# A change to a kernel

A Trainium2 kernel in raw Bass. Each change is traced through the code before it is run; then its result is given, and at the end why.

## The inputs

From the reference program:

~~~python
kernel_name = 'mk_seq_preln_d4_jaxref_r8_ba65c3'
~~~

The reference program's inputs, by name, type and shape:

~~~text
L0_attn_query: float32 [8, 512, 128]
L0_attn_Wq: float32 [128, 128]
L0_attn_bq: float32 [128]
L0_attn_Wk: float32 [128, 128]
L0_attn_bk: float32 [128]
L0_attn_Wv: float32 [128, 128]
L0_attn_bv: float32 [128]
L0_attn_Wo: float32 [128, 128]
L0_attn_bo: float32 [128]
L0_attn_temperature: float32 []
L0_attn_landmark_idx: int32 [64]
L0_ffn_w_gate_w: float32 [128, 8]
L0_ffn_w_gate_b: float32 [8]
L0_ffn_W1: float32 [8, 128, 32]
L0_ffn_b1: float32 [8, 32]
L0_ffn_W2: float32 [8, 32, 128]
L0_ffn_b2: float32 [8, 128]
L1_attn_w_qkv: float32 [128, 192]
L1_attn_w_o: float32 [128, 128]
L1_ffn_Ws1: float32 [128, 512]
L1_ffn_bs1: float32 [512]
L1_ffn_Ws2: float32 [256, 128]
L1_ffn_bs2: float32 [128]
L1_ffn_We1: float32 [12, 128, 768]
L1_ffn_be1: float32 [12, 768]
L1_ffn_We2: float32 [12, 384, 128]
L1_ffn_be2: float32 [12, 128]
L1_ffn_Wr: float32 [128, 12]
L1_ffn_br: float32 [12]
L2_attn_W_in: float32 [128, 384]
L2_attn_W_ctrl: float32 [128, 136]
L2_attn_b_ctrl: float32 [136]
L2_attn_w_q: float32 [128, 1, 4]
L2_attn_w_k: float32 [128, 1, 4]
L2_attn_w_v: float32 [128, 1, 4]
L2_attn_W_out: float32 [128, 128]
L2_attn_b_out: float32 [128]
L2_attn_ramp_logit: float32 [128]
L2_ffn_router_w: float32 [8, 128]
L2_ffn_wg: float32 [8, 128, 512]
L2_ffn_wu: float32 [8, 128, 512]
L2_ffn_wd: float32 [8, 512, 128]
L3_attn_Wqkv: float32 [128, 384]
L3_attn_Wout: float32 [128, 128]
L3_ffn_router_weight: float32 [8, 128]
L3_ffn_router_bias: float32 [8]
L3_ffn_gate_up_proj: float32 [8, 512, 128]
L3_ffn_gate_up_proj_bias: float32 [8, 512]
L3_ffn_down_proj: float32 [8, 128, 256]
L3_ffn_down_proj_bias: float32 [8, 128]
~~~

## The kernel

This version passes the check below. Parts that the changes do not touch are left out, as marked.

~~~python
from contextlib import ExitStack
import numpy as np
import concourse.bass as bass
from concourse import mybir
F32 = mybir.dt.float32
I32 = mybir.dt.int32
U32 = mybir.dt.uint32
BF16 = mybir.dt.bfloat16
ALU = mybir.AluOpType
ACT = mybir.ActivationFunctionType
AX = mybir.AxisListType
P = 128
D = 128
BATCH, SEQ = 8, 512
N = BATCH * SEQ
TILES = N // P
BLK = 512
NBLK = N // BLK
# ... lines 19 to 22 left out
class Core:
    def __init__(self, nc, ctx):
# ... lines 25 to 27 left out
        self.ident = self.sb("ident", [P, P])
# ... lines 29 to 32 left out
        self.table_filled = nc.alloc_semaphore("table_filled")
    def sb(self, name, shape, dt=F32, ctx=None):
        return (ctx or self.ctx).enter_context(self.nc.sbuf_tensor(name, shape, dt))
# ... lines 36 to 45 left out
    def dram(self, name, shape, dt=F32):
        return self.nc.dram_tensor(name, shape, dt, kind="Internal").ap()
# ... lines 48 to 64 left out
def layernorm(core, name, xn_all=None, combined=None):
    nc = core.nc
    var_ready, rstd_ready = core.sem(name + "_var_ready"), core.sem(name + "_rstd_ready")
    xn_ready, turned = core.sem(name + "_xn_ready"), core.sem(name + "_turned")
    copied = core.sem(name + "_copied")
    with ExitStack() as ctx:
# ... lines 71 to 80 left out
        turn = core.ps(name + "_turn", [P, 2, BLK], ctx=ctx)
# ... lines 82 to 135 left out
        def _(act):
# ... lines 137 to 140 left out
            for b in range(NBLK):
# ... lines 142 to 144 left out
                for t in range(TPB):
                    last = act.activation(xn[:, b % ring, t, :], core.x[:, TPB * b + t, :], ACT.Identity,
                                          scale=rstd[:, b % 2, t:t + 1], bias=shift[:, b % 2, t:t + 1])
# ... lines 148 to 151 left out
def add_back(core, name, yT):
    nc = core.nc
    turned, added = core.sem(name + "_turned"), core.sem(name + "_added")
    with ExitStack() as ctx:
        turn = core.ps(name + "_turn", [P, 4, TPB, P], ctx=ctx)
# ... lines 157 to 172 left out
def route(core, name, w_in, b_in, wts, E, K, mode, tau=1.0):
    nc = core.nc
    loaded, logits_ready, biased = core.sem(name + "_loaded"), core.sem(name + "_logits"), core.sem(name + "_biased")
    turned, const_ready = core.sem(name + "_turned"), core.sem(name + "_const")
    shifted, exped = core.sem(name + "_shifted"), core.sem(name + "_exped")
    with ExitStack() as ctx:
        sb = lambda n, s, dt=F32: core.sb(name + "_" + n, s, dt, ctx)
# ... lines 180 to 186 left out
        ps_t = core.ps(name + "_ps_t", [P, 512], ctx=ctx)
# ... lines 188 to 201 left out
        def _(pe):
# ... lines 203 to 212 left out
            last.then_inc(turned, 1)
        @block.scalar
        def _(act):
            act.wait_ge(shifted, 1)
            act.activation(probs[:, :, :], shift[:, :, :], ACT.Exp, scale=1.0 / tau).then_inc(exped, 1)
        @block.vector
        def _(dve):
# ... lines 220 to 224 left out
            dve.wait_ge(turned, 1)
# ... lines 226 to 284 left out
def keep_best(core, name, wts, keep, group_in, before_in, bits_in, per_batch, times_weight):
    nc = core.nc
    E, HALF, PASSES, J = 8, 2, 16, 3
    ncol = HALF if per_batch else 1
    loaded, turned, rows_ready = core.sem(name + "_loaded"), core.sem(name + "_turned"), core.sem(name + "_rows")
    counted, summed = core.sem(name + "_counted"), core.sem(name + "_summed")
    tallied, spread = core.sem(name + "_tallied"), core.sem(name + "_spread")
    chosen, back = core.sem(name + "_chosen"), core.sem(name + "_back")
    with ExitStack() as ctx:
        sb = lambda n, s, dt=F32: core.sb(name + "_" + n, s, dt, ctx)
        group, before = sb("group", [P, P]), sb("before", [P, P])
        bits = sb("bits", [P, PASSES, J], I32)
        rows, gt, eq, incl = (sb(n, [P, HALF, P]) for n in ("rows", "gt", "eq", "incl"))
# ... lines 298 to 317 left out
        def _(pe):
            for h in range(HALF):
                last = pe.transpose(ps_r[:, h, :], flat[:, h * P:(h + 1) * P], core.ident[:, :])
            last.then_inc(turned, 1)
            pe.wait_ge(loaded, 48)
            for i in range(PASSES):
                pe.wait_ge(counted, i + 1)
                pe.matmul(ps_c[:, 0:ncol * J], group[:, :], cnt[:, :, :].rearrange("p c j -> p (c j)"),
                          start=True, stop=True).then_inc(summed, 1)
# ... lines 327 to 340 left out
        def _(dve):
            dve.memset(thr[:, :], 0.0)
            dve.memset(zeros[:, :], 0.0)
            dve.wait_ge(turned, 1)
# ... lines 345 to 349 left out
            def next_bits(i):
# ... lines 351 to 359 left out
                dve.wait_ge(summed, i + 1)
# ... lines 361 to 397 left out
def weight_rows(core, name, wts, E, rows_sb, rows_dram):
    nc = core.nc
    turned, copied, saved = core.sem(name + "_turned"), core.sem(name + "_copied"), core.sem(name + "_saved")
    with ExitStack() as ctx:
        turn = core.ps(name + "_turn", [P, 4, BLK], ctx=ctx)
        block = ctx.enter_context(nc.Block())
        @block.tensor
        def _(pe):
            for b in range(NBLK):
                if b >= 4:
                    pe.wait_ge(copied, b - 3)
                for t in range(TPB):
                    last = pe.transpose(turn[0:E, b % 4, t * P:(t + 1) * P], wts[:, b * TPB + t, :], core.ident[:, :])
                last.then_inc(turned, 1)
        @block.vector
        def _(dve):
            for b in range(NBLK):
                dve.wait_ge(turned, b + 1)
                dve.tensor_copy(rows_sb[0:E, b * BLK:(b + 1) * BLK], turn[0:E, b % 4, :]).then_inc(copied, 1)
        @block.sync
        def _(sp):
            if rows_dram is not None:
# ... lines 420 to 469 stand in the diff
                pe.matmul(ps_g[:, s % 2, :], w1[:, e, c, :], xb, start=True, stop=True).then_inc(S["g_ready"], 1)
                if s >= 2:
# ... lines 472 to 586 stand in the diff
    loaded, up_ready, gelu_done = core.sem(name + "_loaded"), core.sem(name + "_up_ready"), core.sem(name + "_gelu_done")
    act_done, y_ready, added = core.sem(name + "_act_done"), core.sem(name + "_y_ready"), core.sem(name + "_added")
    with ExitStack() as ctx:
        sb = lambda n, s, dt=F32: core.sb(name + "_" + n, s, dt, ctx)
        w1, w2, b1, b2 = sb("w1", [P, C, P]), sb("w2", [P, C, D]), sb("b1", [P, C]), sb("b2", [E, D])
        spread = sb("spread", [P, C, N])
        gelu, act_out = sb("gelu", [P, C, 2, BLK]), sb("act", [P, C, 2, BLK])
        ps_h = core.ps(name + "_ps_h", [P, C, 2, BLK], ctx=ctx)
        ps_y = core.ps(name + "_ps_y", [P, 2, TPB, D], ctx=ctx)
        block = ctx.enter_context(nc.Block())
        @block.sync
        def _(sp):
            sp.dma_start(w1[:, :, :], w1_in).then_inc(loaded, 16)
            sp.dma_start(w2[:, :, :], w2_in).then_inc(loaded, 16)
            sp.dma_start(b1[:, :], b1_in).then_inc(loaded, 16)
            sp.dma_start(b2[:, :], b2_in).then_inc(loaded, 16)
            for e in range(E):
                at = SUB * (e % 4)
                sp.dma_start(spread[at:at + SUB, e // 4, :], rows_dram[e:e + 1, :].to_broadcast([SUB, N]))\
# ... lines 606 to 608 left out
        def _(pe):
            pe.wait_ge(loaded, ALL)
            def down(b):
                pe.wait_ge(act_done, C * (b + 1))
                if b >= 2:
                    pe.wait_ge(added, b - 1)
                for t in range(TPB):
                    cut = slice(t * P, (t + 1) * P)
                    for c in range(C):
                        pe.matmul(ps_y[:, b % 2, t, :], act_out[:, c, b % 2, cut], w2[:, c, :],
                                  start=(c == 0), stop=False)
                    last = pe.matmul(ps_y[:, b % 2, t, :], rows[0:E, b * BLK + t * P:b * BLK + (t + 1) * P], b2[:, :],
                                     start=False, stop=True)
                last.then_inc(y_ready, 1)
            for b in range(NBLK):
                if b >= 2:
                    pe.wait_ge(gelu_done, C * (b - 1))
                for c in range(C):
                    pe.matmul(ps_h[:, c, b % 2, :], w1[:, c, :], core.xT[:, b * BLK:(b + 1) * BLK],
# ... lines 628 to 630 left out
            down(NBLK - 1)
        @block.scalar
        def _(act):
            for b in range(NBLK):
                for c in range(C):
                    act.wait_ge(up_ready, C * b + c + 1)
                    if b >= 2:
                        act.wait_ge(act_done, C * (b - 2) + c + 1)
                    act.activation(gelu[:, c, b % 2, :], ps_h[:, c, b % 2, :], ACT.Gelu, bias=b1[:, c:c + 1])\
                       .then_inc(gelu_done, 1)
        @block.vector
        def _(dve):
            dve.wait_ge(loaded, ALL)
            def add(b):
                dve.wait_ge(y_ready, b + 1)
                xb = core.x[:, b * TPB:(b + 1) * TPB, :]
                dve.tensor_tensor(xb, xb, ps_y[:, b % 2, :, :], ALU.add).then_inc(added, 1)
            for b in range(NBLK):
                for c in range(C):
                    dve.wait_ge(gelu_done, C * b + c + 1)
                    if b >= 2:
                        dve.wait_ge(y_ready, b - 1)
                    dve.tensor_tensor(act_out[:, c, b % 2, :], gelu[:, c, b % 2, :],
                                      spread[:, c, b * BLK:(b + 1) * BLK], ALU.mult).then_inc(act_done, 1)
                if b >= 1:
                    add(b - 1)
            add(NBLK - 1)
def layer0_ffn(core, A):
    layernorm(core, "l0f_ln")
    with ExitStack() as ctx:
        wts = core.sb("l0f_wts", [P, TILES, 8], ctx=ctx)
        rows = core.sb("l0f_rows", [P, N], ctx=ctx)
        rows_dram = core.dram("l0f_rows_dram", [8, N])
# ... lines 664 to 672 left out
def rope_attention(core, name, wqkv_in, wo_in, tables_in, masks_in, identb_in):
    nc = core.nc
    G, KV, PARTS = HEADS // 4, 4, 3
# ... lines 676 to 679 left out
    S = {n: core.sem(f"{name}_{n}") for n in (
        "loaded", "const_ready", "x_var", "xn_ready", "rotated", "split", "scores", "exp_done", "pv_done", "o_copied",
        "work_ready", "work_taken")}
# ... lines 683 to 690 left out
        for at in sorted(ORDER[s]):
            WORK[ORDER[s][at]] = len(WORK)
    with ExitStack() as ctx:
        sb = lambda n, s, dt=F32: core.sb(name + "_" + n, s, dt, ctx)
# ... lines 695 to 716 left out
        rows = lambda par, n: slice(64 * par, 64 * par + n)
        steps = range(-3, BATCH + 1)
        turned = ps_w[:, :, :].rearrange("p a c -> p (a c)").bitcast(BF16)
# ... lines 720 to 734 left out
        def _(sp):
            for dst, src in ((wqkv[:, :], wqkv_in), (table[:, :, :], tables_in), (identb[:, :], identb_in),
                             (masks[:, :, :], masks_in), (wo[:, :], wo_in)):
                sp.dma_start(dst, src).then_inc(S["loaded"], 16)
# ... lines 739 to 748 left out
        def _(pe):
            pe.wait_ge(S["loaded"], LOADED)
            def scores(b, g, u, par):
# ... lines 752 to 763 left out
                for half in range(2):
                    cut = slice(0, P) if half else slice(0, 64)
                    src = masks[rows(par, 64), 4 + half, cut]
                    src = src.rearrange("p (o c) -> p o c", o=1).to_broadcast([64, 1 if u < 2 else 2, cut.stop])
# ... lines 768 to 792 left out
            def work(what, b, g=0):
# ... lines 794 to 805 left out
                if what == "t":
                    pe.wait_ge(S["split"], b + 1)
# ... lines 808 to 850 left out
        def _(dve):
# ... lines 852 to 858 left out
            def take_projections(b):
                dve.wait_ge(S["work_ready"], WORK["p", b, 0] + 1)
                src = ps_w[:, :, :].rearrange("p a (t c) -> p (a t) c", t=2)
# ... lines 862 to 964 left out
            for s in steps:
                for g in range(G):
                    for u in range(5):
                        at = 5 * g + u
                        done = s * G + g - 2
# ... lines 970 to 1002 left out
        def _(pool):
# ... lines 1004 to 1020 left out
            def split(b):
                pool.wait_ge(S["rotated"], b + 1)
                if b >= 1:
                    pool.wait_ge(S["work_ready"], WORK["t", b - 1, 0] + 1)
                by_tile = lambda a: (a[:, 0:QN].rearrange("p (t c) -> p t c", t=TPB),
                                     a[:, QN:QN + KN].rearrange("p (t c) -> p t c", t=TPB))
                srcs, left = by_tile(rot), by_tile(rest)
                part = lambda n: (q_part[:, n, :, :], k_part[:, :, n, :])
                for out, a in zip(part(0), srcs):
                    pool.tensor_copy(out, a)
                pool.drain()
                for out, a, p in zip(left, srcs, part(0)):
                    pool.tensor_tensor(out, a, p, ALU.subtract)
                pool.drain()
                for out, a in zip(part(1), left):
                    pool.tensor_copy(out, a)
                pool.drain()
                for out, a, p in zip(part(2), left, part(1)):
                    last = pool.tensor_tensor(out, a, p, ALU.subtract)
                last.then_inc(S["split"], 1)
# ... lines 1041 to 1047 left out
def alibi_attention(core, name, table_rows, wqkv_in, wo_in, q_rows_in, k_rows_in, masks_in, identb_in):
    nc = core.nc
    G, PAIRS = HEADS // 4, HEADS // 2
    PARTS = 3
    SCALE = float(1.0 / np.sqrt(np.float32(HD)))
    S = {n: core.sem(f"{name}_{n}") for n in (
        "loaded", "const_ready", "combined", "x_var", "xn_ready", "q_split", "k_split", "first_scores", "max_taken", "half_max", "max_split",
        "scores", "exp_done", "pv_done", "o_copied", "work_ready", "work_taken")}
# ... lines 1056 to 1065 left out
        for at in sorted(ORDER[s]):
            WORK[ORDER[s][at]] = len(WORK)
    with ExitStack() as ctx:
        sb = lambda n, s, dt=F32: core.sb(name + "_" + n, s, dt, ctx)
# ... lines 1070 to 1091 left out
        rows = lambda par, n: slice(64 * par, 64 * par + n)
# ... lines 1093 to 1135 left out
        def _(pe):
# ... lines 1137 to 1154 left out
            def diagonal(blocks, par, second, n, done):
                for half in range(2):
                    cut = slice(64, P) if half and not second else slice(0, 64) if second and not half else slice(0, P)
                    src = masks[rows(par, 64), 2 + 2 * second + half, cut]
# ... lines 1159 to 1395 left out
            def split(what, b, n):
                k = "qk".index(what)
                src, r = qk[:, k, :], rest[:, k, :]
                if n == 0:
                    pool.wait_ge(S["work_taken"], WORK[what, b, 0] + 1)
                    if b >= 1:
                        stacked = (q_stacked if what == "q" else k_stacked)[(b - 1) % 3]
                        pool.wait_ge(stacked, 192 * ((b - 1) // 3 + 1))
                    pool.tensor_copy(part[:, k, 0, :], src)
                    pool.drain()
                if n == 1:
                    pool.tensor_tensor(r, src, part[:, k, 0, :], ALU.subtract)
                    pool.drain()
                if n == 2:
                    pool.tensor_copy(part[:, k, 1, :], r)
                    pool.drain()
                if n == 3:
                    pool.tensor_tensor(part[:, k, 2, :], r, part[:, k, 1, :], ALU.subtract)\
                        .then_inc(S["q_split" if what == "q" else "k_split"], 1)
# ... lines 1415 to 1471 left out
RHS = HD + 1
# ... lines 1473 to 1484 left out
        self.scale = core.sb("l0a_scale", [P, 1], F32, ctx)
# ... lines 1486 to 1491 left out
        self.scaled, self.outer_done, self.taken = (core.sem("l0a_" + n) for n in ("scaled", "outer_done", "taken"))
# ... lines 1493 to 1510 left out
        before = store.bands_done
# ... lines 1512 to 1540 left out
    S = {n: core.sem(f"{name}_{n}") for n in (
        "idx_loaded", "loaded", "const_ready", "scale_ready", "rows_ready", "rows_loaded", "l_var", "l_rstd", "l_norm",
        "parts_ready", "x6l_ready", "l6_ready", "kland_turned", "land_turned", "sq_turned", "kland_copied",
        "land_copied", "sq_copied", "w_ready", "w_clamped", "w_exped", "x_var", "xn_ready",
        "k_split", "q_split", "sq_split", "k_written", "q_written", "ones_written", "dist_ready", "relu_done",
        "phi_ready", "phi_used", "z_ready", "z_taken", "rhs_loaded", "work_ready", "work_taken", "m_turned",
# ... lines 1547 to 1560 left out
        sb = lambda n, s, dt=F32: core.sb(name + "_" + n, s, dt, ctx)
# ... lines 1562 to 1697 left out
            def split(what, b):
                which = "qk".index(what)
                src = qk[:, which, :]
                pool.wait_ge(S["work_taken"], WORK[what, b] + 1)
                if b:
                    pool.wait_ge(S[what + "_written"], 16 * b)
                pool.tensor_copy(part[:, which, 0, :], src)
                pool.drain()
                pool.tensor_tensor(rest[:, :], src, part[:, which, 0, :], ALU.subtract)
                pool.drain()
                pool.tensor_copy(part[:, which, 1, :], rest[:, :])
                pool.drain()
                pool.tensor_tensor(part[:, which, 2, :], rest[:, :], part[:, which, 1, :], ALU.subtract)\
                    .then_inc(S[what + "_split"], 1)
                pool.drain()
# ... lines 1713 to 2086 left out
    S = {n: core.sem(f"{name}_{n}") for n in (
        "loaded", "const_ready", "column_ready", "d_stepped", "p_stepped", "d_solved", "p_solved",
        "y_turned", "y_placed", "dist_ready", "relu_done", "phi_ready", "used", "o_copied", "o_turned", "o_normed",
        "a_turned", "a_copied", "y_ready", "x_added")}
# ... lines 2091 to 2094 left out
        sb = lambda n, s, dt=F32: core.sb(name + "_" + n, s, dt, ctx)
# ... lines 2096 to 2240 left out
            def weigh(i):
                act.wait_ge(S["dist_ready"], i + 1)
                if SLOTS <= i and i % 4 == 0:
                    act.wait_ge(phi_saved[(i - SLOTS) // 4], 64)
                act.activation(phi(i), ps[:, 2 + i % 2, :], ACT.Relu).then_inc(S["relu_done"], 1)
                act.wait_ge(S["relu_done"], i + 1)
                act.activation(phi(i), phi(i), ACT.Exp, scale=store.scale[:, 0:1]).then_inc(S["phi_ready"], 1)
# ... lines 2248 to 2335 left out
RHEADS, RD, CHUNK = 4, 32, 32
# ... lines 2337 to 2339 left out
    S = {n: core.sem(f"{name}_{n}") for n in (
        "loaded", "const_ready", "taps_ready", "seq_done", "conv_ready", "ctrl_ready", "silu_done", "square_done", "gates_done",
        "spread_ready", "ss_ready", "norm_ready", "recip_ready", "r_turned", "r_copied", "expanded", "kdiag_ready",
        "prod_ready", "l_ready", "all_read", "l_saved", "qkv_read", "spread_taken")}
    with ExitStack() as ctx:
        sb = lambda n, s, dt=F32: core.sb(name + "_" + n, s, dt, ctx)
# ... lines 2346 to 2515 left out
    loaded, started, done, saved = (core.sem(f"{name}_{n}") for n in ("loaded", "started", "done", "saved"))
    with ExitStack() as ctx:
        sb = lambda n, s, dt=F32: core.sb(name + "_" + n, s, dt, ctx)
# ... lines 2519 to 2557 left out
    S = {n: core.sem(f"{name}_{n}") for n in (
        "loaded", "const_ready", "operands", "step_done", "s_ready", "so_ready", "x_ready", "o1_done", "u_ready", "u_diag_a", "u_diag_v",
        "c_ready", "s_turned", "s_diag_a", "s_diag_v")}
    with ExitStack() as ctx:
        sb = lambda n, s, dt=F32: core.sb(name + "_" + n, s, dt, ctx)
# ... lines 2563 to 2565 left out
        state, turned = sb("state", [P, BATCH, RD]), sb("turned", [P, BATCH, RD])
# ... lines 2567 to 2711 left out
def gated_output(core, name, A, o_all, og):
    nc = core.nc
    S = {n: core.sem(f"{name}_{n}") for n in (
        "loaded", "ramp_exp", "squared", "ss_ready", "root_ready", "recip_ready", "r_turned", "r_copied", "expanded",
        "o_normed", "y_ready", "gated", "turned")}
    with ExitStack() as ctx:
        sb = lambda n, s, dt=F32: core.sb(name + "_" + n, s, dt, ctx)
# ... lines 2719 to 2766 left out
        def _(act):
            def norms(b):
                src = o_all[:, :, bass.ds(b, 1), :].rearrange("p c o t -> p c (o t)")
# ... lines 2770 to 2794 left out
                dve.tensor_tensor(y[:, :], y[:, :], og[:, bass.ds(b * SEQ, SEQ)], ALU.mult).then_inc(S["gated"], 1)
# ... lines 2796 to 2811 left out
        self.last = core.sb("l2a_last", [P, CHUNKS, BATCH], ctx=ctx)
# ... lines 2813 to 2825 left out
def place_tokens(core, name, wts, E, span, slots, weights, blk_row=None):
# ... lines 2827 to 2829 left out
    made, masked, summed = core.sem(name + "_made"), core.sem(name + "_masked"), core.sem(name + "_summed")
    with ExitStack() as ctx:
        sb = lambda n, s, dt=F32: core.sb(name + "_" + n, s, dt, ctx)
        before, ones = sb("before", [P, P]), sb("ones", [P, P])
        mask, at, hit = (sb(n, [P, TILES, E]) for n in ("mask", "at", "hit"))
# ... lines 2835 to 2839 left out
        ps_t = core.ps(name + "_ps_t", [P, BLK], ctx=ctx)
# ... lines 2841 to 2919 left out
def shared_expert(core, name, rows, w1_in, b1_in, w2_in, b2_in, listing, slot_rows, early):
    nc = core.nc
    E, C = b2_in.shape[0], 2
    loaded, gu_ready, gelu_done = core.sem(name + "_loaded"), core.sem(name + "_gu_ready"), core.sem(name + "_gelu_done")
    act_done, y_ready, added = core.sem(name + "_act_done"), core.sem(name + "_y_ready"), core.sem(name + "_added")
    with ExitStack() as ctx:
        sb = lambda n, s, dt=F32: core.sb(name + "_" + n, s, dt, ctx)
        w1, w2, b1, b2 = sb("w1", [P, 2 * C, P]), sb("w2", [P, C, D]), sb("b1", [P, 2 * C]), sb("b2", [E, D])
        gelu, act_out = sb("gelu", [P, 2, BLK]), sb("act", [P, 2, C, BLK])
        ps_g = core.ps(name + "_ps_g", [P, 2, BLK], ctx=ctx)
        ps_u = core.ps(name + "_ps_u", [P, 2, BLK], ctx=ctx)
        ps_y = core.ps(name + "_ps_y", [P, 2, TPB, D], ctx=ctx)
# ... lines 2932 to 2987 left out
            def add(b):
                dve.wait_ge(y_ready, b + 1)
                xb = core.x[:, b * TPB:(b + 1) * TPB, :]
                dve.tensor_tensor(xb, xb, ps_y[:, b % 2, :, :], ALU.add).then_inc(added, 1)
# ... lines 2992 to 3008 left out
class TokenList:
    CHUNKS, WIDE = 4, TILES // 2
    def __init__(self, core, name, slots, xn, rows, ctx):
        sb = lambda n, s, dt=F32: core.sb(name + "_" + n, s, dt, ctx)
        self.slots, self.xn, self.xn_dram, self.tok = slots, xn, rows.xn_dram, rows.tok
        self.nt = rows.tiles
        self.saved, self.counted, self.low_made, self.high_found, self.high_made, self.summed, self.listed = (
            core.sem(f"{name}_{n}") for n in ("saved", "counted", "low_made", "high_found", "high_made", "summed", "listed"))
        self.at, self.high, self.low = (sb(n, [P, 2, TILES]) for n in ("at", "high", "low"))
# ... lines 3018 to 3042 left out
    def weigh(self, pool, c):
        pool.wait_ge(self.high_found, c + 1)
        one = self.one_high[:, c % 2, :, :]
        ids = self.ids[:, c % 2 * self.WIDE:(c % 2 + 1) * self.WIDE]
        pool.tensor_tensor(one, one, self.over(ids, self.nt), ALU.mult).then_inc(self.high_made, 1)
# ... lines 3048 to 3055 left out
        at, high, low = (v[:, :, :] for v in (self.at, self.high, self.low))
# ... lines 3057 to 3067 left out
    def find(self, dve, c):
        if c >= 2:
            dve.wait_ge(self.summed, c - 1)
# ... lines 3071 to 3074 left out
    def note(self, dve):
        dve.wait_ge(self.summed, self.CHUNKS)
# ... lines 3077 to 3099 left out
class SlotRows:
# ... lines 3101 to 3107 left out
    def first(self, u):
        U = len(self.sizes)
        return u // U * sum(self.sizes) + sum(self.sizes[:u % U])
    def count(self, u):
        U = len(self.sizes)
        return 16 * self.sizes[u % U] * (u // U + 1)
    def gather(self, pool, u):
# ... lines 3115 to 3117 left out
        for t in range(self.first(u), self.first(u) + self.sizes[k]):
            pool.indirect_dma_start(out=self.xs[:, t, :], out_offset=None, in_=self.xn_dram[:, :],
                                    in_offset=bass.IndirectOffsetOnAxis(ap=self.tok[:, t:t + 1], axis=0),
                                    bounds_check=N - 1, oob_is_err=False).then_inc(self.loaded[k], 16)
def slot_ffn(core, name, rows, C, func, w_in, w_cols, ready=0, blk_row=None):
# ... lines 3123 to 3125 left out
    U = len(sizes)
    BPW = 1 if gathered else 2
    NW = U // BPW
    MAXT = max(sizes)
    w_loaded = [core.sem(f"{name}_w_loaded{m}") for m in range(NW)]
    y_stored = [core.sem(f"{name}_y_stored{k}") for k in range(U)]
    turned, copied = core.sem(name + "_turned"), core.sem(name + "_copied")
    gu_ready, gate_done, act_done = (core.sem(f"{name}_{n}") for n in ("gu_ready", "gate_done", "act_done"))
    y_ready, y_copied = core.sem(name + "_y_ready"), core.sem(name + "_y_copied")
    with ExitStack() as ctx:
        sb = lambda n, s, dt=F32: core.sb(name + "_" + n, s, dt, ctx)
        w = sb("w", [P, NW, w_cols])
        xsT = sb("xsT", [P, U, MAXT * P])
        gate, act_out = sb("gate", [P, 2, MAXT * P]), sb("act", [P, U, C, MAXT * P])
        y_sb = sb("y", [P, U, MAXT, D])
        ps_t, ps_g, ps_u, ps_y = (core.ps(f"{name}_ps_{n}", [P, 2, BLK], ctx=ctx) for n in ("t", "g", "u", "y"))
        block = ctx.enter_context(nc.Block())
        home = lambda u: u // BPW % NW
        w1 = lambda u, c: w[:, home(u), c * P:(c + 1) * P]
        w2 = lambda u, c: w[:, home(u), (2 * C + c) * P:(2 * C + c + 1) * P]
        b1 = lambda u, c: w[:, home(u), 3 * C * P + c:3 * C * P + c + 1] if gathered else 0.0
# ... lines 3147 to 3150 left out
        def _(sp):
            def load_weights(u):
                if u >= U:
                    sp.wait_ge(y_ready, u - U + BPW)
# ... lines 3155 to 3170 left out
        def _(pool):
            def gather_weights(u):
                if u >= U:
                    pool.wait_ge(y_ready, u - U + 1)
# ... lines 3175 to 3186 left out
        def _(pe):
            def turn(u):
                pe.wait_ge(rows.loaded[u % U], rows.count(u))
                if u >= 2:
                    pe.wait_ge(copied, u - 1)
                for t in range(size(u)):
                    last = pe.transpose(ps_t[:, u % 2, t * P:(t + 1) * P], rows.xs[:, rows.first(u) + t, :],
                                        core.ident[:, :])
                last.then_inc(turned, 1)
            def up(u):
# ... lines 3197 to 3200 left out
                for c in range(C):
                    i = u * C + c
                    if i >= 2:
                        pe.wait_ge(act_done, i - 1)
# ... lines 3205 to 3207 left out
            def down(u):
                pe.wait_ge(act_done, (u + 1) * C)
# ... lines 3210 to 3215 left out
                last.then_inc(y_ready, 1)
# ... lines 3217 to 3224 left out
        def _(act):
            def copy(u):
                act.wait_ge(turned, u + 1)
                act.activation(xsT[:, u % U, 0:width(u)], ps_t[:, u % 2, 0:width(u)], ACT.Copy).then_inc(copied, 1)
            def gates(u):
                if gathered:
                    act.wait_ge(w_loaded[u % U], w_count(u))
                for c in range(C):
                    i = u * C + c
                    act.wait_ge(gu_ready, i + 1)
                    if i >= 2:
                        act.wait_ge(act_done, i - 1)
                    act.activation(gate[:, i % 2, 0:width(u)], ps_g[:, i % 2, 0:width(u)], func, bias=b1(u, c))\
# ... lines 3238 to 3244 left out
        def _(dve):
            def products(u):
# ... lines 3247 to 3249 left out
                if u >= U:
                    dve.wait_ge(y_ready, u - U + 1)
                for c in range(C):
                    i = u * C + c
                    dve.wait_ge(gate_done, i + 1)
                    if gathered:
                        dve.scalar_tensor_tensor(out=act_out[:, u % U, c, 0:n], in0=ps_u[:, i % 2, 0:n],
                                                 scalar=b1(u, C + c), in1=gate[:, i % 2, 0:n],
                                                 op0=ALU.add, op1=ALU.mult).then_inc(act_done, 1)
                    else:
                        dve.tensor_tensor(act_out[:, u % U, c, 0:n], ps_u[:, i % 2, 0:n], gate[:, i % 2, 0:n], ALU.mult)\
                           .then_inc(act_done, 1)
            def copy_out(u):
                dve.wait_ge(y_ready, u + 1)
                if u >= U:
                    dve.wait_ge(y_stored[u % U], 16 * (u // U))
                dve.tensor_copy(y_sb[:, u % U, 0:size(u), :].rearrange("p t d -> p (t d)"), ps_y[:, u % 2, 0:width(u)])\
# ... lines 3267 to 3272 left out
def layer2_ffn(core, A):
    with ExitStack() as ctx:
        xn = core.sb("l2f_xn", [P, TILES, D], ctx=ctx)
        wts = core.sb("l2f_wts", [P, TILES, 8], ctx=ctx)
        rows = SlotRows(core, "l2f", ctx, 4, [3, 2, 3, 2])
# ... lines 3278 to 3282 left out
        slot_ffn(core, "l2f", rows, 4, ACT.Silu, A["L2_w"], 12 * P)
def layer1_ffn(core, A):
    NB = (TABLE_ROWS - 1) // 256
    EARLY = 6
    with ExitStack() as ctx:
# ... lines 3288 to 3291 left out
        rows_of_w = core.sb("l1f_rows", [P, N], ctx=ctx)
        rows = SlotRows(core, "l1f", ctx, NB // 4, [2, 2, 2, 2])
# ... lines 3294 to 3298 left out
            weight_rows(core, "l1f_wr", wts, 13, rows_of_w, None)
            listing = TokenList(core, "l1f_list", slots, xn, rows, early)
            shared_expert(core, "l1fs", rows_of_w, A["L1_ws1"], A["L1_bs1"], A["L1_ws2"], A["L1_b2"], listing, rows, EARLY)
        slot_ffn(core, "l1f", rows, 3, ACT.Gelu, A["L1_w"], 9 * P + 6, EARLY, blk_row)
        layernorm(core, "l2a_ln", combined=(slots, weights, TABLE_ROWS))
def layer3_ffn(core, A, x_out):
    layernorm(core, "l3f_ln")
    with ExitStack() as ctx:
        wts = core.sb("l3f_wts", [P, TILES, 8], ctx=ctx)
        rows = core.sb("l3f_rows", [P, N], ctx=ctx)
# ... lines 3309 to 3315 stand in the diff
    def w1(w):
        e, d, f = w.shape
        return c(w.reshape(e, d, f // P, P))
    def w2(w):
        e, f, d = w.shape
        return c(w.reshape(e, f // P, P, d).transpose(0, 2, 1, 3))
    def cols(b):
        e, f = b.shape
        return c(b.reshape(e, f // P, P).transpose(0, 2, 1))
# ... lines 3325 to 3338 left out
    masks = np.stack([np.where(later, -1e30, 0), np.where(later.T, -1e30, 0), np.eye(P)]).astype(bf16)
# ... lines 3340 to 3377 left out
    pick_ab[0:4, 0] = 0.98 * by_quadrant.T
    pick_ab[4:8, 1] = by_quadrant.T
    def pick(n):
        a = np.zeros((n, RHEADS, n, P), np.float32)
        for i in range(n):
            a[i, :, i] = by_quadrant.T
# ... lines 3384 to 3394 left out
    return {
# ... lines 3396 to 3406 left out
        "L0_wqk": c(np.concatenate([g["L0_attn_Wq"].T[:, rows_first], g["L0_attn_Wk"].T[:, rows_first]], 1)),
        "L0_wkv": c(np.concatenate([g["L0_attn_Wk"].T, g["L0_attn_Wv"].T], 1)),
# ... lines 3409 to 3411 left out
        "L0_wo": c(g["L0_attn_Wo"].T), "L0_bo": g["L0_attn_bo"].reshape(1, D),
# ... lines 3413 to 3415 left out
        "x_in": c(g["L0_attn_query"].reshape(N, D)),
# ... lines 3417 to 3421 left out
        "L0_router_w": g["L0_ffn_w_gate_w"], "L0_router_b": g["L0_ffn_w_gate_b"].reshape(-1, 1),
        "L0_w1": c(g["L0_ffn_W1"].transpose(1, 0, 2).reshape(D, 2, P)), "L0_b1": c(g["L0_ffn_b1"].reshape(2, P).T),
        "L0_w2": c(g["L0_ffn_W2"].reshape(2, P, D).transpose(1, 0, 2)), "L0_b2": g["L0_ffn_b2"],
        "L1_router_w": g["L1_ffn_Wr"], "L1_router_b": g["L1_ffn_br"].reshape(-1, 1),
        "L1_ws1": w1(gate_first(g["L1_ffn_Ws1"][None])), "L1_ws2": w2(g["L1_ffn_Ws2"][None]),
        "L1_bs1": cols(gate_first(g["L1_ffn_bs1"][None])),
        "L1_w": by_row(w1(gate_first(g["L1_ffn_We1"])), w2(g["L1_ffn_We2"]), cols(gate_first(g["L1_ffn_be1"]))),
        "L1_b2": np.concatenate([g["L1_ffn_be2"], g["L1_ffn_bs2"].reshape(1, D)]),
        "L2_router_w": c(g["L2_ffn_router_w"].T),
# ... lines 3431 to 3437 stand in the diff
        core = Core(nc, ctx)
        start(core, A["x_in"])
        for layer in (layer0_attention, layer0_ffn, layer1_attention, layer1_ffn,
                      layer2_attention, layer2_ffn, layer3_attention):
            layer(core, A)
            core.free_sems()
        layer3_ffn(core, A, x_out)
def kernel(**inputs):
    import concourse.bacc as _bacc
# ... lines 3447 to 3449 left out
    A = {k: nc.dram_tensor(k, a.shape, mybir.dt.from_np(a.dtype), kind="ExternalInput").ap()
         for k, a in arrays.items()}
    x_out = nc.dram_tensor("x_out", [N, D], F32, kind="ExternalOutput").ap()
    forward(nc, A, x_out)
    r = _run(nc, [arrays], core_ids=[0])
    return r.results[0]["x_out"].reshape(BATCH, SEQ, D)
~~~

## The check

Each version is built for the chip and then run in the instruction-level simulator with its race detector on. The run must end, and the outputs must be finite and agree with the reference within bounds. A version can fail by a data race, a semaphore race, a deadlock, NaN or inf, wrong values, a read of memory that it has not written, or a refusal by the build. The simulator fills memory that was never written with NaN and refuses most reads of bytes that still belong to an earlier tile.

## Change 1, to the kernel above

~~~diff
--- before.py
+++ after.py
@@ -420,50 +420,58 @@
                 sp.wait_ge(copied, NBLK)
                 sp.dma_start(rows_dram, rows_sb[0:E, :]).then_inc(saved, 16)
                 sp.wait_ge(saved, 16)
-def expert_ffn(core, name, w1_in, w2_in, b1_in, b2_in, rows_dram, E, C, x_out):
+def expert_ffn(core, name, w1_in, w2_in, b1_in, b2_in, rows, rows_dram, E, C, x_out):
     nc = core.nc
     STEPS = E * NBLK * C
-    LAG, RING = 3, 4
+    LAG, RING = 4, 5
+    SLOPE = 1.702
     S = {n: core.sem(f"{name}_{n}") for n in (
         "b_loaded", "b_ready", "g_ready", "u_ready", "g_taken", "u_taken", "clipped", "gated", "scaled", "act_done",
-        "y_ready", "y_taken", "summed", "turned", "added", "stored")}
+        "y_ready", "y_taken", "turned", "added", "stored")}
     w_ready = [core.sem(f"{name}_w_ready{e}") for e in range(E)]
     wb_ready = [core.sem(f"{name}_wb_ready{k}") for k in range(2)]
     with ExitStack() as ctx:
         sb = lambda n, s, dt=F32: core.sb(name + "_" + n, s, dt, ctx)
         w1, w2 = sb("w1", [P, E, 2 * C, P]), sb("w2", [P, E, C, P])
-        b1, b2 = sb("b1", [P, E, 2 * C]), sb("b2", [P, E])
-        wb = sb("wb", [P, 2, N])
+        b1, b2 = sb("b1", [P, E, 2 * C]), sb("b2", [E, P])
+        wb = sb("wb", [P, 2, E, BLK])
         gate, up, sig, act_out = (sb(n, [P, RING, BLK]) for n in ("gate", "up", "sig", "act"))
-        y, yT = sb("y", [P, BLK]), sb("yT", [P, N])
+        yT = sb("yT", [P, 2, BLK])
         ps_g, ps_u, ps_y, ps_t = (core.ps(f"{name}_ps_{n}", [P, 2, BLK], ctx=ctx) for n in "guyt")
         block = ctx.enter_context(nc.Block())
-        split = lambda s: (s // (NBLK * C), s // C % NBLK, s % C)
+        split = lambda s: (s // (E * C), s // C % E, s % C)
         @block.sync
         def _(sp):
             sp.dma_start(w1[:, 0, :, :], w1_in[0]).then_inc(w_ready[0], 16)
             sp.dma_start(b1[:, :, :], b1_in).then_inc(S["b_loaded"], 16)
             sp.dma_start(w2[:, 0, :, :], w2_in[0]).then_inc(w_ready[0], 16)
             sp.dma_start(b2[:, :], b2_in).then_inc(S["b_loaded"], 16)
-            for e in range(E):
-                if e >= 2:
-                    sp.wait_ge(S["y_taken"], (e - 1) * NBLK)
-                sp.dma_start(wb[:, e % 2, :], rows_dram[e:e + 1, :].to_broadcast([P, N])).then_inc(wb_ready[e % 2], 16)
-                if e + 1 < E:
-                    sp.dma_start(w1[:, e + 1, :, :], w1_in[e + 1]).then_inc(w_ready[e + 1], 16)
-                    sp.dma_start(w2[:, e + 1, :, :], w2_in[e + 1]).then_inc(w_ready[e + 1], 16)
+            token_rows = lambda e, b: rows_dram[e:e + 1, b * BLK:(b + 1) * BLK].to_broadcast([P, BLK])
+            sp.dma_start(wb[:, 0, 0, :], token_rows(0, 0)).then_inc(w_ready[0], 16)
+            for e in range(1, E):
+                sp.dma_start(w1[:, e, :, :], w1_in[e]).then_inc(w_ready[e], 16)
+                sp.dma_start(w2[:, e, :, :], w2_in[e]).then_inc(w_ready[e], 16)
+                sp.dma_start(wb[:, 0, e, :], token_rows(e, 0)).then_inc(w_ready[e], 16)
+            def load_rows(b):
+                if b >= 2:
+                    sp.wait_ge(S["act_done"], (b - 1) * E * C)
+                src = rows_dram[:, b * BLK:(b + 1) * BLK].rearrange("(o e) n -> o e n", o=1).to_broadcast([P, E, BLK])
+                sp.dma_start(wb[:, b % 2, :, :], src).then_inc(wb_ready[b % 2], 16)
+            load_rows(1)
             for b in range(NBLK):
+                if b + 2 < NBLK:
+                    load_rows(b + 2)
                 sp.wait_ge(S["added"], b + 1)
                 sp.dma_start(x_out[b * BLK:(b + 1) * BLK, :].rearrange("(t p) d -> p t d", p=P),
                              core.x[:, b * TPB:(b + 1) * TPB, :]).then_inc(S["stored"], 16)
             sp.wait_ge(S["stored"], 16 * NBLK)
-            sp.wait_ge(core.table_filled, 16)
+            sp.wait_ge(core.table_filled, 48)
         @block.tensor
         def _(pe):
             def gate_up(s):
-                e, b, c = split(s)
-                if s % (NBLK * C) == 0:
-                    pe.wait_ge(w_ready[e], 32)
+                b, e, c = split(s)
+                if b == 0 and c == 0:
+                    pe.wait_ge(w_ready[e], 48)
                 xb = core.xT[:, b * BLK:(b + 1) * BLK]
                 if s >= 2:
                     pe.wait_ge(S["g_taken"], s - 1)
@@ -472,115 +480,106 @@
                     pe.wait_ge(S["u_taken"], s - 1)
                 pe.matmul(ps_u[:, s % 2, :], w1[:, e, C + c, :], xb, start=True, stop=True).then_inc(S["u_ready"], 1)
             def down(s):
-                e, b, c = split(s)
-                u = s // C
+                b, e, c = split(s)
+                if e == 0 and c == 0:
+                    if b >= 2:
+                        pe.wait_ge(S["y_taken"], b - 1)
+                    pe.matmul(ps_y[:, b % 2, :], b2[:, :], rows[0:E, b * BLK:(b + 1) * BLK], start=True, stop=False)
                 pe.wait_ge(S["act_done"], s + 1)
-                if c == 0 and u >= 2:
-                    pe.wait_ge(S["y_taken"], u - 1)
-                last = pe.matmul(ps_y[:, u % 2, :], w2[:, e, c, :], act_out[:, s % RING, :],
-                                 start=(c == 0), stop=(c == C - 1))
-                if c == C - 1:
+                end = e == E - 1 and c == C - 1
+                last = pe.matmul(ps_y[:, b % 2, :], w2[:, e, c, :], act_out[:, s % RING, :], start=False, stop=end)
+                if end:
                     last.then_inc(S["y_ready"], 1)
             def turn(b):
-                pe.wait_ge(S["summed"], (E - 1) * NBLK + b + 1)
+                pe.wait_ge(S["y_taken"], b + 1)
                 if b >= 2:
                     pe.wait_ge(S["added"], b - 1)
                 for t in range(TPB):
-                    at = b * BLK + t * P
-                    last = pe.transpose(ps_t[:, b % 2, t * P:(t + 1) * P], yT[:, at:at + P], core.ident[:, :])
+                    last = pe.transpose(ps_t[:, b % 2, t * P:(t + 1) * P], yT[:, b % 2, t * P:(t + 1) * P],
+                                        core.ident[:, :])
                 last.then_inc(S["turned"], 1)
+            pe.wait_ge(S["b_loaded"], 32)
             for s in range(STEPS + LAG):
                 if s < STEPS:
                     gate_up(s)
                 if s >= LAG:
                     down(s - LAG)
-                done = (s - LAG) // C - (E - 1) * NBLK - 2
-                if (s - LAG) % C == C - 1 and done >= 0:
-                    turn(done)
-            turn(NBLK - 2)
+                    b, e, c = split(s - LAG)
+                    if b and e == 1 and c == 1:
+                        turn(b - 1)
             turn(NBLK - 1)
         @block.scalar
         def _(act):
             act.wait_ge(S["b_ready"], 1)
+            def take_y(b):
+                act.wait_ge(S["y_ready"], b + 1)
+                if b >= 2:
+                    act.wait_ge(S["turned"], b - 1)
+                act.activation(yT[:, b % 2, :], ps_y[:, b % 2, :], ACT.Copy).then_inc(S["y_taken"], 1)
             for s in range(STEPS):
-                e, b, c = split(s)
+                b, e, c = split(s)
                 act.wait_ge(S["u_ready"], s + 1)
                 if s >= RING:
                     act.wait_ge(S["scaled"], s - RING + 1)
                 act.activation(up[:, s % RING, :], ps_u[:, s % 2, :], ACT.Identity, bias=b1[:, e, C + c:C + c + 1])\
                    .then_inc(S["u_taken"], 1)
                 act.wait_ge(S["g_taken"], s + 1)
-                if s >= RING:
-                    act.wait_ge(S["act_done"], s - RING + 1)
-                act.activation(sig[:, s % RING, :], gate[:, s % RING, :], ACT.Sigmoid, scale=1.702)\
-                   .then_inc(S["gated"], 1)
+                act.activation(sig[:, s % RING, :], gate[:, s % RING, :], ACT.Silu, scale=SLOPE).then_inc(S["gated"], 1)
+                if b and e == 2 and c == 1:
+                    take_y(b - 1)
+            take_y(NBLK - 1)
         @block.vector
         def _(dve):
             dve.wait_ge(S["b_loaded"], 32)
             dve.tensor_scalar(b1[:, :, C:2 * C], b1[:, :, C:2 * C], 1.0, None, ALU.add).then_inc(S["b_ready"], 1)
             def take_gate(s):
-                e, b, c = split(s)
+                b, e, c = split(s)
                 dve.wait_ge(S["g_ready"], s + 1)
                 if s >= RING:
                     dve.wait_ge(S["gated"], s - RING + 1)
                 dve.tensor_scalar(gate[:, s % RING, :], ps_g[:, s % 2, :], b1[:, e, c:c + 1], 7.0, ALU.add, ALU.min)\
                    .then_inc(S["g_taken"], 1)
             def scale(s):
-                dve.wait_ge(S["g_taken"], s + 1)
                 dve.wait_ge(S["clipped"], s + 1)
+                dve.wait_ge(S["gated"], s + 1)
                 if s >= RING:
                     dve.wait_ge(S["act_done"], s - RING + 1)
-                dve.tensor_tensor(act_out[:, s % RING, :], up[:, s % RING, :], gate[:, s % RING, :], ALU.mult)\
-                   .then_inc(S["scaled"], 1)
-            def weigh(u):
-                e, b = u // NBLK, u % NBLK
-                dve.wait_ge(S["y_ready"], u + 1)
-                if u:
-                    dve.wait_ge(S["summed"], u)
-                if b == 0:
-                    dve.wait_ge(wb_ready[e % 2], 16 * (e // 2 + 1))
-                yb = yT[:, b * BLK:(b + 1) * BLK]
-                dve.scalar_tensor_tensor(out=yb if e == 0 else y[:, :], in0=ps_y[:, u % 2, :], scalar=b2[:, e:e + 1],
-                                         in1=wb[:, e % 2, b * BLK:(b + 1) * BLK], op0=ALU.add, op1=ALU.mult)\
-                   .then_inc(S["y_taken"], 1)
-                dve.drain()
-                if e:
-                    dve.tensor_tensor(yb, yb, y[:, :], ALU.add).then_inc(S["summed"], 1)
-                else:
-                    dve.sem_inc(S["summed"], 1)
+                dve.scalar_tensor_tensor(out=act_out[:, s % RING, :], in0=up[:, s % RING, :], scalar=1.0 / SLOPE,
+                                         in1=sig[:, s % RING, :], op0=ALU.mult, op1=ALU.mult).then_inc(S["scaled"], 1)
             def add(b):
                 dve.wait_ge(S["turned"], b + 1)
                 xb = core.x[:, b * TPB:(b + 1) * TPB, :]
                 dve.tensor_tensor(xb, xb, ps_t[:, b % 2, :].rearrange("p (t d) -> p t d", t=TPB), ALU.add)\
                    .then_inc(S["added"], 1)
-            for s in range(STEPS + LAG + 1):
+            for s in range(STEPS + 1):
                 if s < STEPS:
                     take_gate(s)
-                if 1 <= s <= STEPS:
+                if s:
                     scale(s - 1)
-                u = (s - LAG - 1) // C
-                if (s - LAG - 1) % C == C - 1 and u >= 0:
-                    weigh(u)
-                    if u - (E - 1) * NBLK - 3 >= 0:
-                        add(u - (E - 1) * NBLK - 3)
-            for b in range(NBLK - 3, NBLK):
-                add(b)
+                    b, e, c = split(s - 1)
+                    if b and e == 5 and c == 0:
+                        add(b - 1)
+            add(NBLK - 1)
         @block.gpsimd
         def _(pool):
             def clip(s):
                 pool.wait_ge(S["u_taken"], s + 1)
                 pool.tensor_scalar(up[:, s % RING, :], up[:, s % RING, :], 8.0, -6.0, ALU.min, ALU.max)\
                     .then_inc(S["clipped"], 1)
-            def multiply(s):
+            def weigh(s):
+                b, e, c = split(s)
                 pool.wait_ge(S["scaled"], s + 1)
-                pool.wait_ge(S["gated"], s + 1)
-                pool.tensor_tensor(act_out[:, s % RING, :], act_out[:, s % RING, :], sig[:, s % RING, :], ALU.mult)\
+                if b and e == 0 and c == 0:
+                    pool.wait_ge(wb_ready[b % 2], 16 * ((b + 1) // 2))
+                if b == 0 and c == 0:
+                    pool.wait_ge(w_ready[e], 48)
+                pool.tensor_tensor(act_out[:, s % RING, :], act_out[:, s % RING, :], wb[:, b % 2, e, :], ALU.mult)\
                     .then_inc(S["act_done"], 1)
             for s in range(STEPS + 1):
                 if s < STEPS:
                     clip(s)
                 if s:
-                    multiply(s - 1)
+                    weigh(s - 1)
 def masked_ffn(core, name, rows, rows_dram, w1_in, b1_in, w2_in, b2_in):
     nc = core.nc
     E, C, SUB = 8, 2, 32
@@ -3309,7 +3308,7 @@
         rows_dram = core.dram("l3f_rows_dram", [8, N])
         route(core, "l3f_route", A["L3_router_w"], A["L3_router_b"], wts, 8, 4, "topk")
         weight_rows(core, "l3f_wr", wts, 8, rows, rows_dram)
-        expert_ffn(core, "l3f", A["L3_w1"], A["L3_w2"], A["L3_b1"], A["L3_b2"], rows_dram, 8, 2, x_out)
+        expert_ffn(core, "l3f", A["L3_w1"], A["L3_w2"], A["L3_b1"], A["L3_b2"], rows, rows_dram, 8, 2, x_out)
 def packed(inputs):
     g = {k: np.asarray(v) for k, v in inputs.items()}
     c = np.ascontiguousarray
@@ -3431,7 +3430,7 @@
         "L2_w": by_row(w1(np.concatenate([g["L2_ffn_wg"], g["L2_ffn_wu"]], 2)), w2(g["L2_ffn_wd"])),
         "L3_router_w": c(g["L3_ffn_router_weight"].T), "L3_router_b": g["L3_ffn_router_bias"].reshape(-1, 1),
         "L3_w1": w1(g["L3_ffn_gate_up_proj"].transpose(0, 2, 1)), "L3_w2": w2(g["L3_ffn_down_proj"].transpose(0, 2, 1)),
-        "L3_b1": c(cols(g["L3_ffn_gate_up_proj_bias"]).transpose(1, 0, 2)), "L3_b2": c(g["L3_ffn_down_proj_bias"].T),
+        "L3_b1": c(cols(g["L3_ffn_gate_up_proj_bias"]).transpose(1, 0, 2)), "L3_b2": g["L3_ffn_down_proj_bias"],
     }
 def forward(nc, A, x_out):
     with ExitStack() as ctx:
~~~

### Trace

1. The hunks, in order.
   - Signature: adds `rows`; `LAG, RING` 3,4 → 4,5; `SLOPE`; semaphore `summed` removed.
   - Buffers: `b2` [E,P], `wb` [P,2,E,BLK], rings of 5, `yT` [P,2,BLK], `y` removed; `split` becomes block-major.
   - Sync: a third DMA on each `w_ready[e]`, `load_rows` on `wb_ready`, tail wait `table_filled` 16 → 48.
   - Tensor: `gate_up` waits 48; `down` accumulates a whole block in `ps_y[b % 2]` after a bias matmul; `turn` reads two-slot `yT`.
   - Scalar: `take_y`, Silu for Sigmoid, one wait removed.
   - Vector: `scale` becomes `scalar_tensor_tensor`; `weigh` removed; `add` moved.
   - Gpsimd: `weigh` multiplies by `wb`.
   - Caller passes `rows`; `L3_b2` loses its transpose.

2. Space. The four rings grow from 32 to 40 KiB per partition, `wb` stays at 32 KiB, `yT` falls from 16 to 4 KiB and `y` (2 KiB) goes. The sum shrinks by several KiB. PSUM remains four tensors of two banks, eight in all.

3. Arithmetic. Silu of 1.702·g is 1.702·g·sigmoid(1.702·g), and `scalar=1.0 / SLOPE` removes the factor. The old result was up·gate·sigmoid, so they agree. The old output was the sum over e of weight·(w2·act + b2). The new one weights act before w2 and adds `b2[:, :]` against `rows[0:E, ...]`: K=8, M=128, N=512, giving the weighted bias sum. `L3_b2` without the transpose must be [8,128] for `b2` [E,P]; the old transpose gave [P,E], so it fits. Values agree.

4. Who writes `rows`? `weight_rows` does, by `tensor_copy(rows_sb[0:E, ...])` for all eight blocks, and its sync engine waits `copied` = NBLK and `saved` = 16 before its Block ends. `masked_ffn` likewise reads `rows[0:E, ...]` in a matmul. `b2` is covered by `pe.wait_ge(S["b_loaded"], 32)`, the full count of its two DMAs.

5. Weight counts. `w_ready[0]` receives w1, w2 and `wb[:, 0, 0, :]`: 48. Each later e receives three DMAs: 48. Tensor and gpsimd both wait for the full sum, so no partial mixture satisfies either. The Trainium skill's DMA page says only the full count means that all data landed; 48 is the full count here.

6. `wb` rows. Block 1 gives `wb_ready[1]`=16, and `16 * ((1 + 1) // 2)` is 16. Block 2 needs 16 on sem 0, its first load; block 3 needs 32 on sem 1; block 7 needs 64, after loads 1, 3, 5, 7. Can load 2 overwrite slot 0 early? It waits `act_done` ≥ 16, so all sixteen block-0 weighs have finished. Load 4 waits 48, after block 2. Two loads on one semaphore are never in flight together.

7. Ring of `act_out`. STEPS is 8·8·2 = 128. `scale(s)` waits for the gpsimd product of s-5; what orders it behind the matmul reading that slot? For s=5, `take_gate(6)` comes first and waits `g_ready` ≥ 7. Tensor order is `gate_up(5)`, `down(1)`, `gate_up(6)`, with `down(0)` at trip 4. The Trainium skill states that matmuls start and complete in program order, so `down(0)` finished. Middle, s=60: `take_gate(61)` lies behind `down(56)`, and slot 0 was last read by `down(55)`. Last, s=127: there is no later gate, but `take_gate(127)` lies behind `down(122)`, exactly the step needed. The race closes with no margin at the end.

8. Other rings. `gate` is now read only by the scalar engine, and `take_gate(s)` waits `gated` ≥ s-4, so step s-5 was read; dropping the `g_taken` wait from `scale` loses nothing. `sig` slot s-5 is read by `scale(s-5)`; the scalar engine waits `scaled` ≥ s-4 before writing `up`, and that wait precedes the `sig` write too. The removed `act_done` wait belonged to the old gpsimd reader.

9. `ps_y`. Bias matmul `start=True`, sixteen matmuls `start=False`, the last with `stop`. Block 2 reuses bank 0 after `y_taken` ≥ 1, raised when `take_y(0)` completed. While the scalar engine reads bank 0, tensor writes bank 1. No other group opens in either bank, so the zero-region rule that `first_mm` clears a whole bank harms nothing.

10. Possible cycle among `take_y`, `turn` and `add`. For b=1: the scalar engine runs `take_y(0)` after step 21; `y_ready`=1 comes from `down(15)` at tensor trip 19. Tensor runs `turn(0)` after `down(19)`, trip 23; `gate_up(21)` was issued by then, so the scalar engine can reach step 21. `add(0)` follows `scale(26)`, which needs nothing behind `turn(0)` except ordinary steps. For b=3, `take_y(2)` waits `turned` ≥ 1, long met, and `turn(2)` waits `added` ≥ 1, met at step 26. At the end, `take_y(7)` needs `down(127)`, `turn(7)` waits `added` ≥ 6, and `add(6)` at step 122 already makes 7. No cycle.

11. Sync loop. Trip 0 issues load 2 after `act_done` 16, then waits `added` ≥ 1 (step 26). Trip 1 issues load 3 after 32. Block 3 is needed at step 48, while `added` ≥ 1 needs only step 26. Trip 5 issues load 7 after 96, and block 7 begins at step 112. No load waits on its own consumer.

12. Operands. Gpsimd touches only SBUF. Vector `scalar_tensor_tensor` has two SBUF tensors at partition 0, so the different-quadrant hang does not arise. Scalar reads `ps_y` and writes SBUF. Silu occurs in the `l2f` call already.

13. `sp.wait_ge(core.table_filled, 48)`. Does the semaphore reach 48? The diff alters no increment of it. The printed lines give only `nc.alloc_semaphore("table_filled")`; the lines that raise it are left out. The earlier wait of 16 shows that at least 16 is reached, and does not bound the total: three completed 16s satisfy it as well as one does. With one fill the sync engine waits for ever after the last store; with three it returns at once. Printed lines settle neither.

14. Weighing. Every traced ring, bank and count closes. The riskiest new access is `scale(s)` overwriting `act_out[s % 5]` after the matmul read, closed by `dve.wait_ge(S["g_ready"], s + 1)` of the following gate together with LAG 4. What remains is the tail constant 48, the one route to a hang, with nothing printed that contradicts it. The forecast is a pass, with a deadlock at that wait as the chief alternative.

Verdict before the run: it passes the check (chance of passing: 69 in 100).

### Result

The version deadlocked.

~~~text
DeadlockException: Deadlock detected!
simulate(): machine quiescent with 5 timeline(s) still parked — deadlock:
  The program has branches, so an instruction said to be still to come may never run.
  Core 0: SP is stuck at I-29043 (UnconditionalBranch, just after kernel.py:465): table_filled (Sem100) is 16 and must be >= 48. Everything found on this core that adds to it has run; SP I-3529 (DMACopy, kernel.py:2135) is the last in program order.
  Core 0: PL is stuck at I-29057 (EventSemaphore, just after kernel.py:576): barrier_Pool_Activation_PE_DVE_SP_gather (Sem96) is 3 and must be >= 4. SP I-29054 (Drain, just after kernel.py:465) would add 1, but comes 1 instruction after I-29043, where SP is stuck.
  Core 0: PE is stuck at I-29051 (EventSemaphore, just after kernel.py:498): barrier_Pool_Activation_PE_DVE_SP_release (Sem97) is 0 and must be >= 1. PL I-29058 (EventSemaphore) would add 4, but comes 1 instruction after I-29057, where PL is stuck.
  Core 0: DVE is stuck at I-29053 (EventSemaphore, just after kernel.py:552): barrier_Pool_Activation_PE_DVE_SP_release (Sem97) is 0 and must be >= 1. PL I-29058 (EventSemaphore) would add 4, but comes 1 instruction after I-29057, where PL is stuck.
  Core 0: ACT is stuck at I-29049 (EventSemaphore, just after kernel.py:518): barrier_Pool_Activation_PE_DVE_SP_release (Sem97) is 0 and must be >= 1. PL I-29058 (EventSemaphore) would add 4, but comes 1 instruction after I-29057, where PL is stuck.
~~~

## Trying a fix

Step 13 already names this fault. The message settles its open count: `table_filled` ends at 16, everything that adds to it has run, and SP waits for 48. The other four engines only wait at the closing barrier behind SP. The changed constant is the fault, so the repair asks for 16 again.

~~~diff
--- before.py
+++ after.py
@@ -466,5 +466,5 @@
                              core.x[:, b * TPB:(b + 1) * TPB, :]).then_inc(S["stored"], 16)
             sp.wait_ge(S["stored"], 16 * NBLK)
-            sp.wait_ge(core.table_filled, 48)
+            sp.wait_ge(core.table_filled, 16)
         @block.tensor
         def _(pe):
~~~

The message shows `table_filled` at 16, so the wait for 16 is met and SP can reach its Drain, which gives the Pool barrier its fourth count. All engines had already reached the end of their blocks, so no other wait in `expert_ffn` hangs. The main remaining risk is a wrong value that the deadlock hid, for example in the rings of five or the moved bias. Chance of passing: 93 in 100.

The patched version passed the check.

The pass confirms that 16 is the count to wait for and that the hang hid no other fault that the check finds; the patched version was not run on a chip. The patch cures the fault and gives up only the raised constant, the rest of the change staying in place. The forecast's "All engines had already reached the end of their blocks" is false for SP, which was stuck at this wait, before its Drain.

## Why change 1 failed

The deciding rule, that a wait passes only when the increments reach its value, comes from the code and the message. Before the change, a wait equal to the total that arrives protected this line. A chip would be harmed too: the Trainium skill's page on debugging hangs lists an unsatisfiable semaphore wait among the usual causes of a kernel hang, and the run would likely end in a timeout.

The trace in hindsight. The forecast in step 14 went wrong. Step 13 quoted the right line, noted that the diff "alters no increment of it", and named the infinite wait, but left one fill and three fills open without weighing them. Only a DMA's full 16 means that all its data landed, the rule that step 5 cites, so a wait of 16 for three fills would have been a faulty guard in a kernel that passed, unless left-out lines wait for the rest. The likely reading was one fill, and a threshold tripled without a new `then_inc` on that semaphore pointed to a deadlock. The fill's own line is left out, so before the run this was strong evidence and not proof. Step 14 named the deadlock as the chief alternative, but said that nothing printed contradicted 48 and still forecast a pass.

Step 14 also says that the following gate's wait closes the `act_out` access. At s=127 no gate follows; there, as step 7 says, the gate of step 127 itself lies behind the needed `down(122)`.

To carry over. When a change raises the value of a wait on a semaphore whose increments it does not touch, compare the new value with the total that its increments reach: for a DMA semaphore raised by 16, 16 per completed DMA. Where those increments are not printed, a run that passed shows that the old value was reached, but does not by itself bound the total. A restructuring that adds DMAs to other semaphores gives this one nothing.
